# Counting of the root-product and update-transpose semaphores in the two relational layers' per-pair stages

A Trainium2 kernel in raw Bass, reviewed for correctness before it was run.

## The reference

~~~python
import numpy as np
import jax
import jax.numpy as jnp
def _softmax(x, axis=-1):
    return jax.nn.softmax(x, axis=axis)
def _gelu(x):
    return jax.nn.gelu(x, approximate=True)
def _silu(x):
    return jax.nn.silu(x)
def _sigmoid(x):
    return jax.nn.sigmoid(x)
def _layernorm(x, axis=-1, eps=1e-05):
    m = jnp.mean(x, axis=axis, keepdims=True)
    v = jnp.var(x, axis=axis, keepdims=True)
    return (x - m) / jnp.sqrt(v + eps)
def _scatter_add(tgt, idx, src, axis=0):
    return tgt.at[idx].add(src)
def _segment_sum(src, seg, n):
    return jax.ops.segment_sum(src, seg, n)
kernel_name = 'mk_gnn_preln_d2_gnn_r8_ecd1c1'
def setup_inputs(seed: int=0):
    np.random.seed(seed)
    _w = jnp.asarray
    def _rec_inputs():
        import jax
        import jax.numpy as jnp
        _gk = jax.random.key(seed)
        x = -0.0006008 + 1.001 * jax.random.normal(jax.random.fold_in(_gk, 1), (6250, 128), jnp.float32)
        src = jax.random.randint(jax.random.fold_in(_gk, 2), (100000,), 0, 6250, jnp.int32)
        dst = jnp.minimum((6250 * jax.random.uniform(jax.random.fold_in(_gk, 3), (100000,)) ** 2.0).astype(jnp.int32), 49999)
        _o = jnp.argsort(dst, stable=True)
        src = src[_o]
        dst = dst[_o]
        edge_attr_10 = jax.random.uniform(jax.random.fold_in(_gk, 12), (100000, 10), jnp.float32, 0.0, 1)
        edge_attr_4 = 0.00109026 + 0.999989 * jax.random.normal(jax.random.fold_in(_gk, 13), (100000, 4), jnp.float32)
        edge_type_4 = jax.random.randint(jax.random.fold_in(_gk, 15), (100000,), 0, 4, jnp.int32)
        edge_weight = jax.random.uniform(jax.random.fold_in(_gk, 16), (100000,), jnp.float32, 0.0, 0.999996)
        return (x, src, dst, edge_attr_10, edge_attr_4, edge_type_4, edge_weight)
    x, src, dst, edge_attr_10, edge_attr_4, edge_type_4, edge_weight = _rec_inputs()
    def _L0_gnn_setup():
        import jax, jax.numpy as jnp
        import numpy as np
        NUM_RELATIONS = 4
        N_NODES = 2500
        N_EDGES = 40000
        F_IN = 128
        HID = 128
        EMB = 128
        def _rgcn_conv(x, src, dst, edge_type, edge_weight, W, root, bias):
            xj = x[src]
            m = jnp.zeros((xj.shape[0], W.shape[2]), dtype=x.dtype)
            for r in range(W.shape[0]):
                mask = (edge_type == r).astype(x.dtype)[:, None]
                m = m + mask * (xj @ W[r])
            m = m * edge_weight[:, None]
            out = jax.ops.segment_sum(m, dst, num_segments=x.shape[0])
            return out + x @ root + bias
        key = jax.random.key(seed)
        ks = jax.random.split(key, 10)
        return {'x': jax.random.normal(ks[0], (N_NODES, F_IN), dtype=jnp.float32), 'edge_index': jax.random.randint(ks[1], (2, N_EDGES), 0, N_NODES, dtype=jnp.int64 if jax.config.jax_enable_x64 else jnp.int32).astype(jnp.int32), 'edge_type': jax.random.randint(ks[2], (N_EDGES,), 0, NUM_RELATIONS).astype(jnp.int32), 'edge_weight': jax.random.uniform(ks[3], (N_EDGES,), dtype=jnp.float32), 'W1': jax.random.normal(ks[4], (NUM_RELATIONS, F_IN, HID), dtype=jnp.float32) * 0.05, 'root1': jax.random.normal(ks[5], (F_IN, HID), dtype=jnp.float32) * 0.05, 'b1': jax.random.normal(ks[6], (HID,), dtype=jnp.float32) * 0.05, 'W2': jax.random.normal(ks[7], (NUM_RELATIONS, HID, EMB), dtype=jnp.float32) * 0.05, 'root2': jax.random.normal(ks[8], (HID, EMB), dtype=jnp.float32) * 0.05, 'b2': jax.random.normal(ks[9], (EMB,), dtype=jnp.float32) * 0.05}
    _L0_gnn_all = _L0_gnn_setup()
    _L0_gnn_in = {k: v for k, v in _L0_gnn_all.items() if k in ('W1', 'root1', 'b1', 'W2', 'root2', 'b2')}
    del _L0_gnn_all
    def _L1_gnn_setup():
        import jax, jax.numpy as jnp
        import numpy as np
        N = 6250
        E = 100000
        MUL = 32
        NB = 10
        RN = 100
        NUM_NEIGHBORS = 16
        INV_SQRT3 = 1.0 / np.sqrt(3.0).astype(np.float32)
        def _lin_irreps(x0, x1, W0, W1):
            fan = x0.shape[-1]
            y0 = x0 @ W0 / jnp.sqrt(jnp.asarray(fan, x0.dtype))
            y1 = jnp.einsum('num,uw->nwm', x1, W1) / jnp.sqrt(jnp.asarray(x1.shape[1], x1.dtype))
            return (y0, y1)
        key = jax.random.key(seed)
        ks = jax.random.split(key, 13)
        x = jax.random.normal(ks[0], (N, MUL * 4), jnp.float32)
        edge_src = jax.random.randint(ks[1], (E,), 0, N, dtype=jnp.int32)
        edge_dst = jax.random.randint(ks[2], (E,), 0, N, dtype=jnp.int32)
        edge_attr = jax.random.normal(ks[3], (E, 4), jnp.float32)
        edge_length_embedded = jax.random.uniform(ks[4], (E, NB), dtype=jnp.float32)
        W_si_0e = jax.random.normal(ks[5], (MUL, MUL), jnp.float32)
        W_si_1o = jax.random.normal(ks[6], (MUL, MUL), jnp.float32)
        W_l1_0e = jax.random.normal(ks[7], (MUL, MUL), jnp.float32)
        W_l1_1o = jax.random.normal(ks[8], (MUL, MUL), jnp.float32)
        W_fc1 = jax.random.normal(ks[9], (NB, RN), jnp.float32)
        W_fc2 = jax.random.normal(ks[10], (RN, 4 * MUL), jnp.float32)
        W_l2_0e = jax.random.normal(ks[11], (2 * MUL, MUL), jnp.float32)
        W_l2_1o = jax.random.normal(ks[12], (2 * MUL, MUL), jnp.float32)
        return dict(x=x, edge_src=edge_src, edge_dst=edge_dst, edge_attr=edge_attr, edge_length_embedded=edge_length_embedded, W_si_0e=W_si_0e, W_si_1o=W_si_1o, W_l1_0e=W_l1_0e, W_l1_1o=W_l1_1o, W_fc1=W_fc1, W_fc2=W_fc2, W_l2_0e=W_l2_0e, W_l2_1o=W_l2_1o)
    _L1_gnn_all = _L1_gnn_setup()
    _L1_gnn_in = {k: v for k, v in _L1_gnn_all.items() if k in ('W_si_0e', 'W_si_1o', 'W_l1_0e', 'W_l1_1o', 'W_fc1', 'W_fc2', 'W_l2_0e', 'W_l2_1o')}
    del _L1_gnn_all
    return {'x': x, 'src': src, 'dst': dst, 'edge_attr_10': edge_attr_10, 'edge_attr_4': edge_attr_4, 'edge_type_4': edge_type_4, 'edge_weight': edge_weight, 'L0_gnn_W1': _L0_gnn_in['W1'], 'L0_gnn_root1': _L0_gnn_in['root1'], 'L0_gnn_b1': _L0_gnn_in['b1'], 'L0_gnn_W2': _L0_gnn_in['W2'], 'L0_gnn_root2': _L0_gnn_in['root2'], 'L0_gnn_b2': _L0_gnn_in['b2'], 'L1_gnn_W_si_0e': _L1_gnn_in['W_si_0e'], 'L1_gnn_W_si_1o': _L1_gnn_in['W_si_1o'], 'L1_gnn_W_l1_0e': _L1_gnn_in['W_l1_0e'], 'L1_gnn_W_l1_1o': _L1_gnn_in['W_l1_1o'], 'L1_gnn_W_fc1': _L1_gnn_in['W_fc1'], 'L1_gnn_W_fc2': _L1_gnn_in['W_fc2'], 'L1_gnn_W_l2_0e': _L1_gnn_in['W_l2_0e'], 'L1_gnn_W_l2_1o': _L1_gnn_in['W_l2_1o']}
def reference(x, src, dst, edge_attr_10, edge_attr_4, edge_type_4, edge_weight, L0_gnn_W1, L0_gnn_root1, L0_gnn_b1, L0_gnn_W2, L0_gnn_root2, L0_gnn_b2, L1_gnn_W_si_0e, L1_gnn_W_si_1o, L1_gnn_W_l1_0e, L1_gnn_W_l1_1o, L1_gnn_W_fc1, L1_gnn_W_fc2, L1_gnn_W_l2_0e, L1_gnn_W_l2_1o):
    import jax
    import jax.numpy as jnp
    def _L0_gnn_ref(x, edge_index, edge_type, edge_weight, W1, root1, b1, W2, root2, b2):
        import jax, jax.numpy as jnp
        import numpy as np
        NUM_RELATIONS = 4
        N_NODES = 2500
        N_EDGES = 40000
        F_IN = 128
        HID = 128
        EMB = 128
        def _rgcn_conv(x, src, dst, edge_type, edge_weight, W, root, bias):
            xj = x[src]
            m = jnp.zeros((xj.shape[0], W.shape[2]), dtype=x.dtype)
            for r in range(W.shape[0]):
                mask = (edge_type == r).astype(x.dtype)[:, None]
                m = m + mask * (xj @ W[r])
            m = m * edge_weight[:, None]
            out = jax.ops.segment_sum(m, dst, num_segments=x.shape[0])
            return out + x @ root + bias
        src, dst = (edge_index[0], edge_index[1])
        ew = (edge_weight - edge_weight.min()) / (edge_weight.max() - edge_weight.min() + 1e-08)
        h = jax.nn.relu(_rgcn_conv(x, src, dst, edge_type, ew, W1, root1, b1))
        h = _rgcn_conv(h, src, dst, edge_type, ew, W2, root2, b2)
        return h
    def _L1_gnn_ref(x, edge_src, edge_dst, edge_attr, edge_length_embedded, W_si_0e, W_si_1o, W_l1_0e, W_l1_1o, W_fc1, W_fc2, W_l2_0e, W_l2_1o):
        import jax, jax.numpy as jnp
        import numpy as np
        N = 6250
        E = 100000
        MUL = 32
        NB = 10
        RN = 100
        NUM_NEIGHBORS = 16
        INV_SQRT3 = 1.0 / np.sqrt(3.0).astype(np.float32)
        def _lin_irreps(x0, x1, W0, W1):
            fan = x0.shape[-1]
            y0 = x0 @ W0 / jnp.sqrt(jnp.asarray(fan, x0.dtype))
            y1 = jnp.einsum('num,uw->nwm', x1, W1) / jnp.sqrt(jnp.asarray(x1.shape[1], x1.dtype))
            return (y0, y1)
        n = x.shape[0]
        x0 = x[:, :MUL]
        x1 = x[:, MUL:].reshape(n, MUL, 3)
        h = jax.nn.relu(edge_length_embedded @ W_fc1 / jnp.sqrt(jnp.float32(NB)))
        w = h @ W_fc2 / jnp.sqrt(jnp.float32(RN))
        wA, wB, wC, wD = (w[:, :MUL], w[:, MUL:2 * MUL], w[:, 2 * MUL:3 * MUL], w[:, 3 * MUL:])
        si0, si1 = _lin_irreps(x0, x1, W_si_0e, W_si_1o)
        y0, y1 = _lin_irreps(x0, x1, W_l1_0e, W_l1_1o)
        g0 = y0[edge_src]
        g1 = y1[edge_src]
        sh0 = edge_attr[:, 0]
        sh1 = edge_attr[:, 1:4]
        outA = wA * g0 * sh0[:, None]
        outB = wB[:, :, None] * g0[:, :, None] * sh1[:, None, :]
        outC = wC[:, :, None] * g1 * sh0[:, None, None]
        outD = wD * jnp.einsum('eum,em->eu', g1, sh1) * INV_SQRT3
        seg = lambda v: jax.ops.segment_sum(v, edge_dst, num_segments=n)
        inv_sqrt_nn = 1.0 / jnp.sqrt(jnp.float32(NUM_NEIGHBORS))
        mid0 = jnp.concatenate([seg(outA), seg(outD)], axis=1) * inv_sqrt_nn
        mid1 = jnp.concatenate([seg(outB), seg(outC)], axis=1) * inv_sqrt_nn
        o0, o1 = _lin_irreps(mid0, mid1, W_l2_0e, W_l2_1o)
        out0 = si0 + 0.5 * o0
        out1 = si1 + 0.5 * o1
        return jnp.concatenate([out0, out1.reshape(n, MUL * 3)], axis=1)
    edge_index = jnp.stack([src, dst])
    h = jnp.maximum(_layernorm(x, axis=-1), 0.0)
    x = x + _L0_gnn_ref(h, edge_index, edge_type_4, edge_weight, L0_gnn_W1, L0_gnn_root1, L0_gnn_b1, L0_gnn_W2, L0_gnn_root2, L0_gnn_b2)
    h = jnp.maximum(_layernorm(x, axis=-1), 0.0)
    x = x + _L1_gnn_ref(h, src, dst, edge_attr_4, edge_attr_10, L1_gnn_W_si_0e, L1_gnn_W_si_1o, L1_gnn_W_l1_0e, L1_gnn_W_l1_1o, L1_gnn_W_fc1, L1_gnn_W_fc2, L1_gnn_W_l2_0e, L1_gnn_W_l2_1o)
    return x
_drawn_inputs = setup_inputs
def setup_inputs(seed=0):
    import zlib
    import numpy as np
    out = dict(_drawn_inputs(seed))
    spreads = {}
    factors = {'edge_attr_10': 3.465,
     'L0_gnn_b2': 3.709,
     'L1_gnn_W_l1_1o': 2.852,
     'L1_gnn_W_l2_0e': 3.013}
    for name, (base, spread) in spreads.items():
        noise = np.random.default_rng([zlib.crc32(name.encode()), seed]).standard_normal(out[name].shape)
        drawn = base * np.exp(spread * noise) if base else spread * noise
        out[name] = jnp.asarray(drawn.astype(out[name].dtype))
    for name, factor in factors.items():
        out[name] = (out[name] * factor).astype(out[name].dtype)
    return out
~~~

## The kernel before

This version passed the check below.

Parts that the change does not touch are left out, as marked.

~~~python
from contextlib import ExitStack
import numpy as np
import concourse.bass as bass
from concourse import mybir
P = 128
N = 6250
E = 100000
F = 128
R = 4
MUL = 32
G4 = 4
NBAS = 10
RN = 100
EPS = 1e-5
ST_TILES = 4
ST_EDGES = ST_TILES * P
BODY = 4
BODY_TILES = BODY * ST_TILES
WINDOW = P
NODE_STS = -(-N // P)
FAST_BODIES = -(-(-(-E // ST_EDGES)) // BODY)
GEN_BODIES = -(-(E // ST_EDGES + 1 + NODE_STS) // BODY)
FAST_STS = FAST_BODIES * BODY
GEN_STS = GEN_BODIES * BODY
AHEAD = 4
IN_TILES = (FAST_STS + AHEAD) * ST_TILES
ALL_STS = GEN_STS + AHEAD
ALL_TILES = ALL_STS * ST_TILES
E_TILES = -(-E // P)
NO_NODE = 8191
FAR = 4.0e6
PREP = 4
NODE_BLOCKS = -(-(NODE_STS * P + WINDOW) // (PREP * P)) * PREP
NODES = NODE_BLOCKS * P
PREP_STEPS = NODE_BLOCKS // PREP
OUT_STEPS = (N // P) // PREP
X_FIRST = 3 * PREP
OUT_REST = N - OUT_STEPS * PREP * P
PAIR = 2
PAIR_COLS = PAIR * P
PAIRS = -(-NODE_STS // PAIR)
LAG = 26
TAIL = FAST_BODIES - LAG
BODY_LOG = BODY.bit_length() - 1
SRC, DST, TYP, EW, SH = 0, 1, 2, 3, 4
FIELDS = 8
ROW = FIELDS + NBAS
ST_P = FAST_STS // 2
def build(nc, d):
    f32, i32 = mybir.dt.float32, mybir.dt.int32
    ALU, ACT, AX = mybir.AluOpType, mybir.ActivationFunctionType, mybir.AxisListType
    IDX = bass.IndirectOffsetOnAxis
    ds = bass.ds
    table_rel = [nc.dram_tensor(f"table_rel{n}", [rows * R, F], f32).ap()
                 for n, rows in enumerate((NODES, PAIRS * PAIR_COLS))]
    table_y = nc.dram_tensor("table_y", [PAIRS * PAIR_COLS, F], f32).ap()
    basis_t = nc.dram_tensor("basis_t", [NBAS, ALL_TILES * P], f32).ap()
    rows_d = nc.dram_tensor("rows_d", [ALL_TILES * P, ROW], f32).ap()
    w0_d = nc.dram_tensor("w0_d", [1, FAST_STS], f32).ap()
    wide_d = nc.dram_tensor("wide_d", [1, FAST_STS], f32).ap()
    ctx = ExitStack()
    with ctx:
        def sb(name, shape, dt=f32):
            return ctx.enter_context(nc.sbuf_tensor(name, shape, dt))
        def sem(name):
            return ctx.enter_context(nc.semaphore(name))
        X = sb("X", [P, NODE_BLOCKS, F])
        ACC = sb("ACC", [P, 2, NODES])
        BN = sb("BN", [P, NODE_BLOCKS, 6])
        MOM = sb("MOM", [P, 5, NODE_BLOCKS])
        DEV = sb("DEV", [P, 2, NODE_BLOCKS])
        RDEV = sb("RDEV", [P, NODE_BLOCKS])
        SHIFT = sb("SHIFT", [P, NODE_BLOCKS])
        RW = sb("RW", [P, 2, PREP, F])
        SUMS = sb("SUMS", [P, PAIR_COLS])
        H = sb("H", [P, PAIR_COLS])
        TB = sb("TB", [P, 2, PREP, R * F])
        V = sb("V", [P, FIELDS, ALL_TILES])
        W0B = sb("W0B", [P, ALL_STS])
        W0I = sb("W0I", [1, ALL_STS + 4], i32)
        NBR = sb("NBR", [1, 2], i32)
        MINMAX = sb("MINMAX", [P, 4])
        MMALL = sb("MMALL", [P, 4])
        WST = sb("WST", [ST_P, 5, 2])
        LEASTI = sb("LEASTI", [ST_P, 2], i32)
        LEAST = sb("LEAST", [ST_P, 2])
        WIDE = sb("WIDE", [1, FAST_STS + 4])
        WREL = sb("WREL", [F, 2, R * F])
        ROOT = sb("ROOT", [F, 2, F])
        BIAS = sb("BIAS", [F, 2])
        BD = sb("BD", [P, 4, F])
        BDN = sb("BDN", [P, 4, F])
        FC1 = sb("FC1", [NBAS, RN])
        FC2 = sb("FC2", [RN, F])
        IDENT = sb("IDENT", [P, P])
        IOTAI = sb("IOTAI", [P, P], i32)
        IOTA = sb("IOTA", [P, P])
        STAGE = sb("STAGE", [P, BODY, ST_TILES], i32)
        GT = sb("GT", [P, BODY_TILES, F])
        OH = sb("OH", [P, 2, ST_TILES, WINDOW])
        GS = sb("GS", [P, 2, ST_TILES, F])
        MSG = TB[:, :, 0:ST_TILES, 0:2 * F].rearrange("p s v (h f) -> p s v h f", f=F)
        DOT = sb("DOT", [P, ST_TILES, 3, MUL])
        DSUM = sb("DSUM", [P, 2, ST_TILES, MUL])
        WBG = sb("WBG", [P, ST_TILES, MUL])
        EA = sb("EA", [NBAS, BODY, ST_EDGES])
        HR = sb("HR", [RN, 2, ST_EDGES])
        PS = ctx.enter_context(nc.psum_tensor("PS", [P, 8, 512], f32))
        B_OUT, B_HID, B_W = 0, 2, 4
        B_UP, B_TR, B_TAB = 2, 3, 4
        B_ROOT = 6
        NS = NODE_STS
        SOME = 4
# ... lines 114 to 119 left out
        FILL_TILES = ALL_TILES // 16
        FILL = carve(ROW * FILL_TILES).rearrange("p (t f) -> p t f", f=ROW)
        BLK, TMPE = carve(E_TILES), carve(E_TILES)
        ONES, LOWER = carve(P), carve(P)
        SMALL = carve(8 * NS).rearrange("p (k n) -> p k n", n=NS)
        assert max(at, ALL_TILES * SOME, 4 * ST_EDGES) <= NODES
        DSTS = ACC[0:ST_P, 0, 0:2 * ST_EDGES].rearrange("p (k e) -> p k e", k=2)
        DSTM = ACC[0:ST_P, 0, 2 * ST_EDGES:4 * ST_EDGES].rearrange("p (k e) -> p k e", k=2)
        BLKI = sb("BLKI", [P, E_TILES], i32)[:, :]
        SLOTI = sb("SLOTI", [P, ALL_STS], i32)[:, :]
        SLOT = sb("SLOT", [P, ALL_STS])[:, :]
        EROW = sb("EROW", [P, ROW])[:, :]
        SMALLI = sb("SMALLI", [P, NS], i32)[:, :]
        POSI = sb("POSI", [P, 1], i32)[:, :]
# ... lines 134 to 183 left out
        s_zero = [sem(f"sums_zeroed{h}") for h in range(2)]
        r_mm = [sem(f"root_product{n}") for n in range(3)]
        r_ev = [sem(f"root_copied{n}") for n in range(3)]
        staged = [sem(f"indices_staged{n}") for n in range(3)]
# ... lines 188 to 197 left out
        d_step = sem("product_steps")
        x_mm = sem("update_transposed")
        x_ev = sem("update_added")
        f_mm = sem("final_product")
# ... lines 202 to 231 left out
        def settle(e):
            e.sem_inc(s_settled, 1)
        @block.sync
        def _(sp):
            for n in range(3):
                sp.sem_inc(t_free[n], 2)
            x_v = d["x"].rearrange("(b p) f -> p b f", p=P)
            def load_x(k, b):
# ... lines 240 to 264 left out
            def table_out(n, width, dst):
# ... lines 266 to 271 left out
                with sp.Fori(0, PREP_STEPS // 2) as j:
                    for q in range(2):
                        store(j * 2 + 1 + q, 1 - q)
                        sp.wait_ge(t_out[n][q], j * 16 + 16)
                        sp.sem_inc(t_free[n], 1)
            relations = [t.rearrange("(n r) f -> n (r f)", r=R) for t in table_rel]
            table_out(0, R * F, relations[0])
# ... lines 279 to 304 left out
            def blocks_out(n, width, dst):
# ... lines 306 to 310 left out
                with sp.Fori(0, PAIRS // 2) as j:
                    for q in range(2):
                        store(j * 2 + 1 + q, 1 - q)
                        sp.wait_ge(t_out[n][q], j * 16 + 16)
                        sp.sem_inc(t_free[n], 1)
            blocks_out(1, R * F, relations[1])
            blocks_out(2, F, table_y)
# ... lines 318 to 335 left out
        def _(pool):
# ... lines 337 to 355 left out
            with pool.If(nb > FAST_BODIES):
# ... lines 357 to 363 left out
                pool.wait_ge(g_filled, 16 * 16)
                pool.sem_inc(g_free, 1)
                with pool.Fori(0, E_TILES) as t:
                    pool.wait_ge(g_row, t + 1)
# ... lines 368 to 372 left out
                    pool.wait_ge(g_scat, t * 16 + 16)
                    pool.sem_inc(g_free, 1)
            def gathers(n, table):
                stores = PREP_STEPS if n == 0 else PAIRS
# ... lines 377 to 396 left out
        def _(v):
# ... lines 398 to 433 left out
            def root_copies():
                with v.Fori(0, PREP_STEPS) as i:
                    v.wait_ge(r_mm[0], i + 1)
                    nc.vector.tensor_scalar(ACC[:, 0, step_cols(i)],
                                            PS[:, ds(B_TAB + i % 4, 1), :].rearrange("p o n -> p (o n)"),
                                            BIAS[:, 0:1], None, ALU.add).then_inc(r_ev[0], 1)
                v.wait_ge(r_ev[0], PREP_STEPS + 4)
            v.sem_inc(t_ev[0][1], 2)
            for n in range(3):
                v.sem_inc(add_done[n], 2)
                v.sem_inc(r_ev[n], 1 if n else 4)
            v.sem_inc(x_ev, 1)
            v.sem_inc(prod_done, 2)
            v.sem_inc(f_add, 2)
            v.wait_ge(s_x[0], 16)
            for i in range(2):
# ... lines 450 to 488 left out
            with v.If(nb > FAST_BODIES):
# ... lines 490 to 505 left out
                v.wait_ge(g_tot, 1)
                glink(nc.vector.tensor_scalar(SMALLI, PS[:, B_OUT, 0:NS], float(ST_EDGES - 1), None, ALU.add))
                shift = ST_EDGES.bit_length() - 1
                glink(nc.vector.tensor_single_scalar(SMALLI, SMALLI, shift, ALU.arith_shift_right))
                glink(nc.vector.tensor_single_scalar(SMALLI, SMALLI, shift, ALU.arith_shift_left))
                glink(nc.vector.tensor_copy(SMALL[:, 1, 1:NS], SMALLI[:, 0:NS - 1]))
                cur, step = 1, 1
                while step < NS:
                    glink(nc.vector.tensor_copy(SMALL[:, 3 - cur, 0:step], SMALL[:, cur, 0:step]))
                    glink(nc.vector.tensor_tensor(SMALL[:, 3 - cur, step:NS], SMALL[:, cur, step:NS],
                                                  SMALL[:, cur, 0:NS - step], ALU.add))
                    cur, step = 3 - cur, step * 2
                NEXT = SMALL[:, 3, :]
                glink(nc.vector.tensor_copy(NEXT, SMALL[:, cur, :]))
                v.wait_ge(g_const, 1)
                glink(nc.vector.tensor_copy(SLOT, SLOTI))
                glink(nc.vector.memset(W0B[:, :], 0.0))
                done = count[g_v.name]
                with v.Fori(1, NS) as b:
                    nc.vector.scalar_tensor_tensor(W0B[:, :], SLOT, SMALL[:, cur, ds(b, 1)], W0B[:, :],
                                                   ALU.is_ge, ALU.add).then_inc(g_v, 1)
                    v.wait_ge(g_v, b + done)
                count[g_v.name] += NS - 1
                glink(nc.vector.tensor_scalar(W0B[:, :], W0B[:, :], float(P), None, ALU.mult))
                HOT, AT, ATHOT, POS = (SMALL[:, k, :] for k in range(4, 8))
                done = count[g_v.name]
                with v.Fori(0, E_TILES) as t:
                    nc.vector.tensor_scalar(HOT, IOTA[:, 0:NS], BLK[:, ds(t, 1)], None,
                                            ALU.is_equal).then_inc(g_hot, 1)
                    v.wait_ge(g_free, t + 1)
                    nc.vector.tensor_scalar(POS[:, 1:2], V[:, DST, ds(t, 1)], float(N), FAR,
                                            ALU.is_ge, ALU.mult)
                    v.wait_ge(g_hot, t + 1)
                    v.wait_ge(g_rank, t + 1)
                    nc.vector.tensor_tensor(AT, PS[:, B_OUT, 0:NS], NEXT, ALU.add).then_inc(g_v, 1)
                    v.wait_ge(g_v, t * 4 + done + 1)
                    nc.vector.tensor_tensor(ATHOT, AT, HOT, ALU.mult).then_inc(g_v, 1)
                    v.wait_ge(g_v, t * 4 + done + 2)
                    nc.vector.reduce_sum(POS[:, 0:1], ATHOT, AX.X).then_inc(g_v, 1)
                    nc.vector.tensor_tensor(NEXT, NEXT, PS[:, B_OUT, 64:64 + NS], ALU.add).then_inc(g_v, 1)
                    v.wait_ge(g_v, t * 4 + done + 4)
                    nc.vector.tensor_copy(EROW[:, 0:FIELDS], V[:, :, ds(t, 1)].rearrange("p f o -> p (f o)"))
                    nc.vector.tensor_tensor(POSI, POS[:, 0:1], POS[:, 1:2], ALU.add).then_inc(g_row, 1)
                count[g_v.name] += 4 * E_TILES
                for k in range(FIELDS // SOME):
                    v.wait_ge(g_land, 16 * k + 16)
                    nc.vector.tensor_copy(V[:, k * SOME:(k + 1) * SOME, :].rearrange("p f t -> p t f"), land
                                          ).then_inc(g_taken, 1)
                v.wait_ge(g_taken, FIELDS // SOME)
            v.wait_ge(s_const, 4)
            nc.vector.scalar_tensor_tensor(V[:, TYP, :], V[:, SRC, :], float(R), V[:, TYP, :],
                                           ALU.mult, ALU.add).then_inc(s_edges, 1)
            dst4 = V[:, DST, :].rearrange("p (s v) -> p s v", v=ST_TILES)
            nc.vector.tensor_tensor(dst4, dst4, W0B[:, :].unsqueeze(2).to_broadcast([P, ALL_STS, ST_TILES]),
                                    ALU.subtract)
            nc.vector.tensor_copy(W0I[:, 1:1 + ALL_STS], W0B[0:1, :])
            v.wait_ge(s_mmall, 1)
            link(nc.vector.tensor_tensor(MMALL[:, 2:3], MMALL[:, 0:1], MMALL[:, 1:2], ALU.add))
            link(nc.vector.tensor_scalar(MMALL[:, 2:3], MMALL[:, 2:3], 1e-8, None, ALU.add))
            link(nc.vector.reciprocal(MMALL[:, 3:4], MMALL[:, 2:3]))
            link(nc.vector.tensor_scalar(V[:, EW, :], V[:, EW, :], MMALL[:, 1:2], MMALL[:, 3:4],
                                         ALU.add, ALU.mult))
            offs = [v.alloc_register(f"window_{s}") for s in range(BODY)]
            def window_at(s):
                return v.snap(offs[s], min_val=0, max_val=NODES - WINDOW)
            def add_sums(n, half, at, bank, k):
                v.wait_ge(msg_done[n], k + 2)
                v.wait_ge(add_done[n], k + 2)
                acc = ACC[:, half, ds(at, WINDOW)] if n < 2 else ACC[:, :, ds(at, WINDOW)]
                cols = WINDOW if n < 2 else 2 * WINDOW
                sums = PS[:, B_OUT + bank, 0:cols]
                if n == 2:
                    sums = sums.rearrange("p (h w) -> p h w", h=2)
                nc.vector.tensor_tensor(acc, acc, sums, ALU.add).then_inc(add_done[n], 1)
            def no_stages(s, b, i):
                pass
            def table_1_stages(s, b, i=None):
                if s == 1:
                    v.wait_ge(r_mm[1], b + 1)
                    nc.vector.tensor_scalar(ACC[:, 1, pair_cols(b)], PS[:, B_ROOT, 0:PAIR_COLS], BIAS[:, 1:2], None,
                                            ALU.add).then_inc(r_ev[1], 1)
            def table_2_stages(s, b, i=None):
                x1 = X[:, ds(b * PAIR, PAIR), :]
                def rows(bank):
                    return PS[:, bank, 0:PAIR_COLS].rearrange("p (c f) -> p c f", f=F)
                if s == 1:
                    v.wait_ge(x_mm, b + 1)
                    nc.vector.tensor_tensor(x1, x1, rows(B_UP), ALU.add).then_inc(x_ev, 1)
                    v.wait_ge(x_ev, b + 2)
                    settle(v)
                    statistics(1, b, PAIR)
                    scale_and_shift(1, b, PAIR)
                if s == 3:
                    v.wait_ge(r_mm[2], b + 1)
                    nc.vector.tensor_tensor(x1, x1, rows(B_ROOT), ALU.add).then_inc(r_ev[2], 1)
            def windows(i):
                v.load(offs, W0I[0:1, ds(i * BODY, BODY)])
                return [window_at(s) for s in range(BODY)]
            def rgcn(n, stages):
                link(nc.vector.memset(PS[:, B_OUT + 1, :], 0.0))
                def body(i):
                    at = windows(i)
                    def supertile(s):
                        k = i * BODY + s
                        v.wait_ge(msg_done[n], k + 1)
                        for j in range(ST_TILES):
                            t = ds(i * BODY_TILES + s * ST_TILES + j, 1)
                            last = nc.vector.tensor_scalar(OH[:, s % 2, j, :], IOTA[:, :], V[:, DST, t],
                                                           V[:, EW, t], ALU.is_equal, ALU.mult)
                        last.then_inc(oh_ready[n], 1)
                        add_sums(n, n, at[s], (s + 1) % 2, k)
                    return supertile
                edge_loop(v, nb, body, stages)
                v.load([offs[0]], W0I[0:1, ds(nb * BODY, 1)])
                add_sums(n, n, window_at(0), 1, nb * BODY)
                with v.Fori(tail, PAIRS) as b:
                    for s in range(BODY):
                        stages(s, b)
            def conv():
                with v.Fori(0, nb) as i:
                    v.load(offs, W0I[0:1, ds(i * BODY, BODY)])
                    at = [window_at(s) for s in range(BODY)]
                    for s in range(BODY):
                        k = i * BODY + s
                        t = ds(i * BODY_TILES + s * ST_TILES, ST_TILES)
                        four = [P, ST_TILES, 3, MUL]
                        g = GT[:, s * ST_TILES:(s + 1) * ST_TILES, :].rearrange("p v (g u) -> p v g u", u=MUL)
                        gs = GS[:, s % 2, :, :].rearrange("p v (g u) -> p v g u", u=MUL)
                        w = PS[:, B_W + s % 2, :].rearrange("p (v g u) -> p v g u", v=ST_TILES, u=MUL)
                        msg = MSG[:, s % 2].rearrange("p v h (g u) -> p v h g u", u=MUL)
                        sh1 = V[:, SH + 1:SH + 4, t].rearrange("p m v -> p v m").unsqueeze(3).to_broadcast(four)
                        v.wait_ge(msg_done[2], k + 1)
                        v.wait_ge(prod_done, k + 2)
                        nc.vector.tensor_tensor(OH[:, s % 2, :, :],
                                                IOTA[:, :].unsqueeze(1).to_broadcast([P, ST_TILES, WINDOW]),
                                                V[:, DST, t].unsqueeze(2).to_broadcast([P, ST_TILES, WINDOW]),
                                                ALU.is_equal)
                        v.wait_ge(gs_done, k + 1)
                        nc.vector.tensor_tensor(DOT[:, :, :, :], g[:, :, 1:4, :], sh1, ALU.mult).then_inc(d_step, 1)
                        v.wait_ge(fc2_done, k + 3)
                        nc.vector.tensor_tensor(WBG[:, :, :], w[:, :, 1, :], g[:, :, 0, :], ALU.mult
                                                ).then_inc(d_step, 1)
                        v.wait_ge(d_step, k * 4 + 1)
                        nc.vector.tensor_tensor(DSUM[:, 0, :, :], DOT[:, :, 0, :], DOT[:, :, 1, :], ALU.add
                                                ).then_inc(d_step, 1)
                        nc.vector.tensor_tensor(msg[:, :, 0, 0, :], w[:, :, 0, :], gs[:, :, 0, :], ALU.mult)
                        v.wait_ge(d_step, k * 4 + 3)
                        nc.vector.tensor_tensor(DSUM[:, 1, :, :], DSUM[:, 0, :, :], DOT[:, :, 2, :], ALU.add
                                                ).then_inc(d_step, 1)
                        nc.vector.tensor_tensor(msg[:, :, 1, 1:4, :], w[:, :, 2, :].unsqueeze(2).to_broadcast(four),
                                                gs[:, :, 1:4, :], ALU.mult)
                        nc.vector.tensor_tensor(msg[:, :, 0, 1:4, :], WBG[:, :, :].unsqueeze(2).to_broadcast(four),
                                                sh1, ALU.mult)
                        v.wait_ge(d_step, k * 4 + 4)
                        nc.vector.tensor_tensor(msg[:, :, 1, 0, :], w[:, :, 3, :], DSUM[:, 1, :, :], ALU.mult
                                                ).then_inc(prod_done, 1)
                        add_sums(2, None, at[s], (s + 1) % 2, k)
                v.load([offs[0]], W0I[0:1, ds(nb * BODY, 1)])
                add_sums(2, None, window_at(0), 1, nb * BODY)
            v.wait_ge(s_w, 8 * 16)
            root_copies()
            v.wait_ge(s_bd, 16 * 16)
            nc.vector.tensor_scalar(BD[:, 0:2, :], BD[:, 0:2, :], float(MUL) ** -0.5, None, ALU.mult)
            link(nc.vector.tensor_scalar(BD[:, 2:4, :], BD[:, 2:4, :],
                                         0.5 * float(2 * MUL) ** -0.5 * 16.0 ** -0.5 * float(RN) ** -0.5,
                                         None, ALU.mult))
            link(nc.vector.tensor_scalar(BD[0:MUL, 3, 0:MUL], BD[0:MUL, 3, 0:MUL], 3.0 ** -0.5, None, ALU.mult))
            nc.vector.tensor_copy(BDN[:, :, 0:MUL], BD[:, :, 0:MUL])
            for m in range(3):
                last = nc.vector.tensor_copy(BDN[:, :, MUL:F].rearrange("p k (u m) -> p k u m", m=3)[:, :, :, m],
                                             BD[:, :, MUL * (m + 1):MUL * (m + 2)])
            last.then_inc(s_bdn, 1)
            rgcn(0, table_1_stages)
            rgcn(1, table_2_stages)
            for h in range(2):
                v.wait_ge(s_zero[h], 1 + h)
            link(nc.vector.memset(PS[:, B_OUT + 1, :], 0.0))
            conv()
            with v.Fori(0, PREP_STEPS) as i:
                v.wait_ge(f_mm, i + 1)
                x4 = X[:, ds(i * PREP, PREP), :]
                nc.vector.tensor_tensor(x4, x4, PS[:, ds(B_TAB + i % 2, 1), :].rearrange("p o (c f) -> p (o c) f", f=F),
                                        ALU.add).then_inc(f_add, 1)
        @block.scalar
        def _(act):
            for n in range(3):
                act.sem_inc(t_ev[n][0], 1 if n else 2)
            def roots(n, i, blocks=PREP):
                act.wait_ge(s_agg[n], i + 1)
                b = ds(i * blocks, blocks)
                nc.scalar.activation(DEV[:, 1, b], DEV[:, 0, b], ACT.Sqrt).then_inc(s_dev[n], 1)
            def norm(b, row):
                return nc.scalar.activation(row, X[:, b, :].rearrange("p o f -> p (o f)"), ACT.Relu,
                                            scale=RDEV[:, b], bias=SHIFT[:, b])
            def norms(i):
                act.wait_ge(s_stat[0], i + 1)
                act.wait_ge(tp_mm[0], i + 1)
                for c in range(PREP):
                    last = norm(ds(i * PREP + c, 1), RW[:, ds(i % 2, 1), c, :].rearrange("p o f -> p (o f)"))
                last.then_inc(s_norm[0], 1)
            def columns(i):
                act.wait_ge(tp_mm[0], i + 3)
                nc.scalar.activation(ACC[:, 1, step_cols(i)], PS[:, B_TR, :], ACT.Copy).then_inc(ht_ready[0], 1)
            def table_copies(i):
                for c in (0, 2):
                    act.wait_ge(t_mm[0], i * PREP + c + 1)
                    act.wait_ge(t_free[0], i + 1)
                    nc.scalar.activation(TB[:, ds(i % 2, 1), c, :].rearrange("p o f -> p (o f)"),
                                         PS[:, B_TAB + c, :], ACT.Copy).then_inc(t_ev[0][0], 1)
            def table_copy(n, b):
                act.wait_ge(t_mm[n], b + 1)
                act.wait_ge(t_free[n], b + 1)
                slot = ds(b % 2, 1)
                if n == 1:
                    rows, banks = TB[:, slot, 0:PAIR, :], PS[:, B_TAB:B_TAB + PAIR, :]
                else:
                    rows = TB[:, slot, 0:PAIR, 0:F]
                    banks = PS[:, B_TAB, 0:PAIR_COLS].rearrange("p (c f) -> p c f", f=F)
                nc.scalar.activation(rows.rearrange("p o c f -> p (o c) f"), banks, ACT.Copy).then_inc(t_ev[n][0], 1)
            def sums_added(n, i):
                act.wait_ge(add_done[n], (nb if i is None else i) * BODY + 3)
            def table_1_stages(s, b, i=None):
                if s == 0:
                    sums_added(0, i)
                    act.wait_ge(r_mm[1], b)
                    nc.scalar.activation(H[:, :], ACC[:, 0, pair_cols(b)], ACT.Relu).then_inc(ht_ready[1], 1)
                if s == 1:
                    table_copy(1, b)
            def table_2_stages(s, b, i=None):
                if s == 0:
                    sums_added(1, i)
                    act.wait_ge(x_mm, b)
                    nc.scalar.activation(SUMS[:, :], ACC[:, 1, pair_cols(b)], ACT.Copy).then_inc(s_sum, 1)
                if s == 1:
                    roots(1, b, PAIR)
                    act.wait_ge(s_stat[1], b + 1)
                    for c in range(PAIR):
                        last = norm(ds(b * PAIR + c, 1), RW[:, 0, c, :])
                    last.then_inc(s_norm[1], 1)
                if s == 2:
                    act.wait_ge(tp_mm[1], b + 1)
                    nc.scalar.activation(H[:, :], PS[:, B_TR, 0:PAIR_COLS], ACT.Copy).then_inc(ht_ready[2], 1)
                if s == 3:
                    table_copy(2, b)
            def stage(n, slot, tiles):
                field = TYP if n < 2 else SRC
                nc.scalar.activation(STAGE[:, slot, :], V[:, field, tiles], ACT.Copy).then_inc(staged[n], 1)
            def stage_ahead(n, i, s):
                act.wait_ge(msg_done[n], i * BODY + s + 2)
                stage(n, (s + 3) % BODY, ds(i * BODY_TILES + (s + 3) * ST_TILES, ST_TILES))
            roots(0, 0)
            norms(0)
            columns(0)
            roots(0, 1)
            norms(1)
            with act.Fori(0, PREP_STEPS - 2) as i:
                roots(0, i + 2)
                columns(i + 1)
                norms(i + 2)
                table_copies(i)
            columns(PREP_STEPS - 1)
            for i in (PREP_STEPS - 2, PREP_STEPS - 1):
                table_copies(i)
            nb = bodies(act)
            tail = first_after(act)
            def first_stages(n):
                if n:
                    act.wait_ge(staged[n - 1], nb * BODY + 3)
                for s in range(3):
                    stage(n, s, slice(s * ST_TILES, (s + 1) * ST_TILES))
            def rgcn(n, stages):
                def body(i):
                    return lambda s: stage_ahead(n, i, s)
                first_stages(n)
                edge_loop(act, nb, body, stages)
                with act.Fori(tail, PAIRS) as b:
                    for s in range(BODY):
                        stages(s, b)
            act.wait_ge(s_edges, 1)
            rgcn(0, table_1_stages)
            rgcn(1, table_2_stages)
            first_stages(2)
            def relu(slot, k):
                act.wait_ge(fc1_done, k + 1)
                nc.scalar.activation(HR[:, slot, :], PS[0:RN, B_HID + slot, :], ACT.Relu,
                                     scale=float(NBAS) ** -0.5).then_inc(relu_done, 1)
            relu(0, 0)
            with act.Fori(0, nb) as i:
                for s in range(BODY):
                    k = i * BODY + s
                    act.wait_ge(fc2_done, k + 2)
                    relu((s + 1) % 2, k + 1)
                    act.wait_ge(prod_done, k + 1)
                    for j in range(ST_TILES):
                        act.wait_ge(gathered[s * ST_TILES + j], (i + nb * 2 + 1) * 16)
                        last = nc.scalar.activation(GS[:, s % 2, j, :], GT[:, s * ST_TILES + j, :], ACT.Copy,
                                                    scale=V[:, SH, ds(i * BODY_TILES + s * ST_TILES + j, 1)])
                    last.then_inc(gs_done, 1)
                    stage_ahead(2, i, s)
        @block.tensor
        def _(pe):
            for n in range(3):
                pe.sem_inc(msg_done[n], 2)
            pe.sem_inc(tp_mm[0], 2)
            pe.sem_inc(fc2_done, 2)
            def cols(b, n=1):
                return slice(b * P, (b + n) * P)
            def transposed_rows(i):
                pe.wait_ge(s_norm[0], i + 1)
                if i:
                    pe.wait_ge(ht_ready[0], i)
                for c in range(PREP):
                    last = nc.tensor.transpose(PS[:, B_TR, c * P:(c + 1) * P], RW[:, i % 2, c, :], IDENT[:, :])
                last.then_inc(tp_mm[0], 1)
            def table_products(i):
                pe.wait_ge(ht_ready[0], i + 1)
                for c in range(PREP):
                    pe.wait_ge(t_ev[0][c % 2], i * 2 + c // 2 + 1)
                    nc.tensor.matmul(PS[:, B_TAB + c, :], ACC[:, 1, cols(i * PREP + c)], WREL[:, 0, :],
                                     start=True, stop=True).then_inc(t_mm[0], 1)
            def root_products():
                for e in range(2):
                    pe.wait_ge(t_ev[0][e], PREP_STEPS * 2 + 2)
                for i in range(PREP_STEPS):
                    pe.wait_ge(r_ev[0], i + 1)
                    nc.tensor.matmul(PS[:, B_TAB + i % 4, :], ROOT[:, 0, :], ACC[:, 1, cols(i * PREP, PREP)],
                                     start=True, stop=True).then_inc(r_mm[0], 1)
            def table_1_stages(s, b, i=None):
                if s == 0:
                    pe.wait_ge(ht_ready[1], b + 1)
                    pe.wait_ge(t_ev[1][0], b + 1)
                    for c in range(PAIR):
                        last = nc.tensor.matmul(PS[:, B_TAB + c, :], H[:, cols(c)], WREL[:, 1, :],
                                                start=True, stop=True)
                    last.then_inc(t_mm[1], 1)
                    pe.wait_ge(r_ev[1], b + 1)
                    nc.tensor.matmul(PS[:, B_ROOT, 0:PAIR_COLS], ROOT[:, 1, :], H[:, :], start=True,
                                     stop=True).then_inc(r_mm[1], 1)
            def table_2_stages(s, b, i=None):
                if s == 0:
                    pe.wait_ge(s_sum, b + 1)
                    pe.wait_ge(x_ev, b + 1)
                    settle(pe)
                    for c in range(PAIR):
                        last = nc.tensor.transpose(PS[:, B_UP, cols(c)], SUMS[:, cols(c)], IDENT[:, :])
                    last.then_inc(x_mm, 1)
                if s == 1:
                    pe.wait_ge(s_norm[1], b + 1)
                    settle(pe)
                    for c in range(PAIR):
                        last = nc.tensor.transpose(PS[:, B_TR, cols(c)], RW[:, 0, c, :], IDENT[:, :])
                    last.then_inc(tp_mm[1], 1)
                if s == 2:
                    pe.wait_ge(ht_ready[2], b + 1)
                    pe.wait_ge(t_ev[2][0], b + 1)
                    for c in range(PAIR):
                        last = nc.tensor.matmul(PS[:, B_TAB, cols(c)], H[:, cols(c)], BD[:, 0, :],
                                                start=True, stop=True)
                    last.then_inc(t_mm[2], 1)
                    pe.wait_ge(r_ev[2], b + 1)
                    for c in range(PAIR):
                        last = nc.tensor.matmul(PS[:, B_ROOT, cols(c)], H[:, cols(c)], BDN[:, 1, :],
                                                start=True, stop=True)
                    last.then_inc(r_mm[2], 1)
            def rgcn(n, stages):
                def body(i):
                    def supertile(s):
                        k = i * BODY + s
                        pe.wait_ge(oh_ready[n], k + 1)
                        pe.wait_ge(add_done[n], k + 2)
                        for j in range(ST_TILES):
                            pe.wait_ge(gathered[s * ST_TILES + j], (i + nb * n + 1) * 16)
                            last = nc.tensor.matmul(PS[:, B_OUT + s % 2, 0:WINDOW], GT[:, s * ST_TILES + j, :],
                                                    OH[:, s % 2, j, :], start=j == 0, stop=j == ST_TILES - 1)
                        last.then_inc(msg_done[n], 1)
                    return supertile
                edge_loop(pe, nb, body, stages)
                with pe.Fori(tail, PAIRS) as b:
                    for s in range(BODY):
                        stages(s, b)
            pe.wait_ge(s_const, 4)
            pe.wait_ge(s_w, 8 * 16)
            transposed_rows(0)
# ... lines 889 to 948 left out
def kernel(**a):
# ... lines 950 to 973 left out
    d = {n: nc.dram_tensor(f"in_{n}", x.shape, mybir.dt.from_np(x.dtype), kind="ExternalInput").ap()
         for n, x in arrays.items()}
    d["out"] = nc.dram_tensor("out_x", (N, F), mybir.dt.float32, kind="ExternalOutput").ap()
# ... lines 977 to 980 left out
~~~

## The change

The per-pair stages that run behind the edge loops use `r_mm[1]` and `x_mm` both to publish a PSUM result to Vector and to tell Scalar that `H` or `SUMS` may be rewritten. The change gives each of the two semaphores one starting credit on the Tensor engine and raises every wait on them by one. Scalar's first-trip wait then asks for 1 instead of 0, in the same style as `tp_mm[0]`, `msg_done` and `fc2_done`. The order of the work is meant to stay as it was.

~~~diff
--- before.py
+++ after.py
@@ -580,17 +580,17 @@
             def no_stages(s, b, i):
                 pass
             def table_1_stages(s, b, i=None):
                 if s == 1:
-                    v.wait_ge(r_mm[1], b + 1)
+                    v.wait_ge(r_mm[1], b + 2)
                     nc.vector.tensor_scalar(ACC[:, 1, pair_cols(b)], PS[:, B_ROOT, 0:PAIR_COLS], BIAS[:, 1:2], None,
                                             ALU.add).then_inc(r_ev[1], 1)
             def table_2_stages(s, b, i=None):
                 x1 = X[:, ds(b * PAIR, PAIR), :]
                 def rows(bank):
                     return PS[:, bank, 0:PAIR_COLS].rearrange("p (c f) -> p c f", f=F)
                 if s == 1:
-                    v.wait_ge(x_mm, b + 1)
+                    v.wait_ge(x_mm, b + 2)
                     nc.vector.tensor_tensor(x1, x1, rows(B_UP), ALU.add).then_inc(x_ev, 1)
                     v.wait_ge(x_ev, b + 2)
                     settle(v)
                     statistics(1, b, PAIR)
@@ -726,16 +726,16 @@
                 act.wait_ge(add_done[n], (nb if i is None else i) * BODY + 3)
             def table_1_stages(s, b, i=None):
                 if s == 0:
                     sums_added(0, i)
-                    act.wait_ge(r_mm[1], b)
+                    act.wait_ge(r_mm[1], b + 1)
                     nc.scalar.activation(H[:, :], ACC[:, 0, pair_cols(b)], ACT.Relu).then_inc(ht_ready[1], 1)
                 if s == 1:
                     table_copy(1, b)
             def table_2_stages(s, b, i=None):
                 if s == 0:
                     sums_added(1, i)
-                    act.wait_ge(x_mm, b)
+                    act.wait_ge(x_mm, b + 1)
                     nc.scalar.activation(SUMS[:, :], ACC[:, 1, pair_cols(b)], ACT.Copy).then_inc(s_sum, 1)
                 if s == 1:
                     roots(1, b, PAIR)
                     act.wait_ge(s_stat[1], b + 1)
@@ -806,8 +806,10 @@
         def _(pe):
             for n in range(3):
                 pe.sem_inc(msg_done[n], 2)
             pe.sem_inc(tp_mm[0], 2)
+            pe.sem_inc(r_mm[1], 1)
+            pe.sem_inc(x_mm, 1)
             pe.sem_inc(fc2_done, 2)
             def cols(b, n=1):
                 return slice(b * P, (b + n) * P)
             def transposed_rows(i):
~~~

## The check

The check is the build for the chip, then a run in the instruction-level simulator with its race detector on. The run must end, and the outputs must be finite and agree with the reference within bounds. The ways it can end:

A. it passes
B. a data race: two accesses to the same memory (SBUF, PSUM or DRAM) that nothing orders, a PSUM bank conflict among them
C. a semaphore race: a wait that different increments can meet, or an increment or clear that is not ordered with a wait and can change what the wait sees
D. deadlock or hang: instructions wait on each other for ever, whether the build finds the cycle, the simulator stops, or the run times out
E. NaN or inf turns up in an output or on the way
F. wrong values: finite, but they differ from the reference by more than the check allows
G. a read of memory that was never written or still holds another tile's data, or an access out of bounds
H. the build refuses the kernel: no space, an operand or instruction that the hardware rules do not allow, or a check of the builder such as low-precision accumulation
I. the chip stops the program with an error

## The review, before the run

**Sizes.** `NODE_STS` is 49, so `PAIRS` is 25. `FAST_BODIES` is 49, so `TAIL` is 23. On the fast path, pairs 0 to 22 run inside the edge loop and pairs 23 and 24 in `Fori(tail, PAIRS)`. Each pair gives one increment of `r_mm[1]` in layer 0 and one of `x_mm` in layer 1. With the new credit both run from 1 to 26.

**`r_mm[1]`, publishing.** The root matmul into `PS[:, B_ROOT, 0:PAIR_COLS]` carries `.then_inc(r_mm[1], 1)`. After pair b the count is 1 + (b + 1) = b + 2, which is what Vector now asks with `v.wait_ge(r_mm[1], b + 2)`. The credit alone cannot satisfy pair 0, because that wait needs 2. The bank's reuse is held by `pe.wait_ge(r_ev[1], b + 1)` against Vector's starting credit of 1, which is unchanged.

**`r_mm[1]`, reuse of `H`.** Scalar waits for b + 1 before writing `H` for pair b, so b root products have completed. The table matmuls read the same `H` just before the root matmul on the same engine, and matmuls complete in program order. The count therefore covers both readers. At b = 0 the credit meets the wait, and `H` has no earlier reader in the visible code.

**`x_mm`, publishing.** The second transpose of each pair increments it, so it reads b + 2 after pair b. Vector waits for b + 2 before adding `rows(B_UP)` to `X`. PE may overwrite `B_UP` only after `x_ev` reaches b + 1, where `x_ev` starts at 1. Vector's own `v.wait_ge(x_ev, b + 2)` already used the shifted form and is untouched.

**`x_mm`, reuse of `SUMS`.** Scalar waits for b + 1, so the transposes of pair b − 1 have read `SUMS`. This is the old condition with one added to both sides.

**Semaphore races.** The new `pe.sem_inc` calls stand at the head of the Tensor block, before any wait there. All visible increments of the two semaphores come from PE. Scalar's wait for 1 at pair 0 can be met only by the credit: the first root matmul needs `ht_ready[1]` from the Scalar instruction behind that wait. `x_mm` works the same way through `s_sum`. A sequencer credit followed by engine increments is the form `pe.sem_inc(tp_mm[0], 2)` already had in the passing version.

**Deadlock.** The credits depend on nothing. Each later wait on Scalar names a count that the previous pair's PE work reaches, and each wait on Vector a count that the same pair's PE work reaches. The last waits are 26 on Vector and 25 on Scalar, against a final 26. The tail's `sums_added(n, None)` needs nb·4 + 3, which is a credit of 2 plus nb·4 + 1 adds, and is unchanged.

**Other `r_mm` members.** `r_mm[0]` and `r_mm[2]` get no credit, and their Vector waits (`i + 1`, `b + 1`) stay at the old counts. The credit names index 1 only, so nothing is shifted by mistake.

**`H` in layer 1.** It is rewritten after `tp_mm[1]` reaches b + 1. That transpose comes after all earlier readers of `H` in PE order, so this path does not use the shifted counts.

**Registers and build.** Vector now needs b + 2 in layer 0 where it needed b + 1. In layer 1 both forms already existed. Scalar no longer needs the bare b for these waits. No tensor, access pattern, dtype or semaphore is added.

**Numerics and memory.** No operand or arithmetic changes, and no buffer is read earlier than before.

**Least trusted place.** A wait on `r_mm[1]` or `x_mm` in code that is not shown would now be met one pair early. The zeroing of `ACC` behind `s_zero`, or the rest of the Tensor block, would be the candidates. The natural guards for `ACC` are `ht_ready[1]` and `s_sum`, which mark Scalar's reads of it. `B_UP` and `B_ROOT` are released by `x_ev` and `r_ev`. A hidden wait on either changed semaphore is therefore unlikely.

Chances: A 0.89, B 0.04, C 0.03, D 0.01, E 0.002, F 0.015, G 0.003, H 0.008, I 0.002.

Forecast: A

## The result

The version passed the check.

## Which parts matter

Each of these was run through the same check:

- the change without its part at lines 584 to 584 (from `v.wait_ge(r_mm[1], b + 1)`) of the kernel before: failed with a data race ("PsumBankConflict: PSUM bank conflict (core 0): DVE READ(PS) and the earlier PE WRITE(PS) both use PSUM bank 6, partitions 0-31, and nothing orders them: the earlier instruction is PE instruction #540 and engine DVE is only synchronized with PE instructions through #537. Two engines may not access one 2048-byte PSUM bank within the same 32-partition quadrant at the same time, reads included and whether or not their bytes overlap (here partitions 0-127 on PE and 0-127 on DVE): the bank is one single-ported RAM per partition and the hardware does not arbitr")
- the change without its part at lines 592 to 592 (from `v.wait_ge(x_mm, b + 1)`) of the kernel before: failed with a data race ("PsumBankConflict: PSUM bank conflict (core 0): DVE READ(PS) and the earlier PE WRITE(PS) both use PSUM bank 2, partitions 0-31, and nothing orders them: the earlier instruction is PE instruction #1398 and engine DVE is only synchronized with PE instructions through #1396. Two engines may not access one 2048-byte PSUM bank within the same 32-partition quadrant at the same time, reads included and whether or not their bytes overlap (here partitions 0-127 on PE and 0-127 on DVE): the bank is one single-ported RAM per partition and the hardware does not arbi")
- the change without its part at lines 730 to 730 (from `act.wait_ge(r_mm[1], b)`) of the kernel before: failed with a data race ("RaceCondition: Single-core race (core 0) / WRITE(H) without proper synchronization with prior op READ(H) which is PE instruction #973, but this WRITE is only synchronized with PE instructions through #972. / Prior Instruction I-4882 :  PE Matmult wait:S[root_copied1]>=R[PE_tmp_4875] out=[dt.float32@PS_set+3072:[[4096, 128], [1, 256]]] in=[dt.float32@H_set:[[256, 128], [1, 256]], dt.float32@ROOT_set+128:[[256, 128], [1, 128]]] start_tensor_calc=True stop_tensor_calc=True tile_size=(128, 128) tile_position=(0, 0)  update:S[root_product1]++1")

## Why

The change moves two semaphores by one on both sides. PE adds one starting credit to `r_mm[1]` and one to `x_mm`, and the two waits on each, one on Vector and one on Scalar, rise by one. Every printed wait asks for the same PE work as before.

**Root product to Vector.** After pair b the count of `r_mm[1]` is 1 + (b + 1) = b + 2, and Vector asks `v.wait_ge(r_mm[1], b + 2)` before it reads `PS[:, B_ROOT, 0:PAIR_COLS]`. With the old `b + 1` the credit pays for one product that need not have run, and Vector may read one pair early. The run with that part left out failed so: "DVE READ(PS) and the earlier PE WRITE(PS) both use PSUM bank 6". Bank 6 is `B_ROOT`.

**Update transpose to Vector.** `x_mm` also reaches b + 2 after the second transpose of pair b. The run that kept `v.wait_ge(x_mm, b + 1)` ended in the same kind of conflict on bank 2, which is `B_UP`.

**Rewriting `H` in layer 0.** Scalar waits for `r_mm[1]` at b + 1, which is the credit plus the products of pairs 0 to b − 1. With the old `b`, the wait at pair 1 asks for 1 and the credit alone meets it. The run without this part failed on "WRITE(H) without proper synchronization with prior op READ(H)". The prior instruction reads `H_set` and `ROOT_set` and updates `S[root_product1]`, so it is the root product. Scalar was synchronized through the instruction before it. That fits `act.wait_ge(t_mm[n], b + 1)` in `table_copy`, which covers the table products but not the root product behind them. Inside the edge loop `sums_added(0, i)` appears to give this order as well: the Vector add it waits for comes after Vector's own wait for the previous pair's root product. The instruction numbers agree. The code places #540 at pair 0's root product, and each later body has 19 PE instructions, so #973 is the root product of pair 23, the first pair of `Fori(tail, PAIRS)`. There `sums_added` asks the same count for pairs 23 and 24, so the `r_mm[1]` wait is needed before `H` is written for pair 24.

**Rewriting `SUMS` in layer 1.** Scalar's wait on `x_mm` is now b + 1, so the transposes of pair b − 1 are done. The printed code orders this a second time. In stage 2 of the previous pair Scalar waits for `tp_mm[1]`, whose transposes follow the `SUMS` transposes on PE. Keeping the old `b` there was not run, and by this reading it might be harmless.

**The credits.** `pe.sem_inc(r_mm[1], 1)` and `pe.sem_inc(x_mm, 1)` stand at the head of the Tensor block. Without the first, Scalar at pair 0 would stand at `act.wait_ge(r_mm[1], b + 1)`, ahead of its write of `H`. PE would stand at `pe.wait_ge(ht_ready[1], b + 1)`, ahead of the root product. Scalar would wait for that product's increment and PE for the increment that follows Scalar's write, so neither would move. `x_mm` and `s_sum` form the same pair. Neither case was run.

**Ends of the loops.** `PAIRS` is 25, so both semaphores end at 26. Vector's last wait is 26 and Scalar's is 25, so no wait asks for more than arrives.

**What stays open.** The runs do not test the credits or Scalar's `x_mm` wait. They also do not show which semaphore orders the lines left out; the pass of the whole version shows only that nothing there was upset.

## On a chip

No chip run is shown, so agreement on hardware stays open. The Trainium skill's PSUM page says a sequencer-only increment may fire before earlier engine work completes; by the code that does no harm here, because the two credits publish no data and the counts that release data ride on the matmuls and transposes themselves.

## The review in hindsight

The forecast was right. The deciding step was to write the count after pair b as "1 + (b + 1) = b + 2" and set it against Vector's raised wait, noting that "The credit alone cannot satisfy pair 0". The same was done for `x_mm` and for Scalar's b + 1 on `H`. The three runs with a part left out failed on the two banks and the buffer that those paragraphs name.

One point was thinner than it looked. Under `SUMS` the review credits the `x_mm` wait alone. It did not notice that Scalar's `act.wait_ge(tp_mm[1], b + 1)` in stage 2 already places the next write of `SUMS` behind the same transposes. It also did not see that `sums_added` orders the rewriting of `H` inside the edge loop, so that the failure without the raised wait came in the tail. That does not affect the forecast, but it separates a wait that is needed, the one on `H` in the tail, from waits that may only repeat an order already there.

## What to carry to other kernels

When a starting credit is added to a semaphore and the order of the work is to stay, list every wait on it on every engine and raise each one; a wait left at its old count can be met one trip early. Here, in the three runs made, one missed wait gave a PSUM bank conflict or an overwrite of an operand that nothing ordered after its read. For each wait, write the count after trip b next to the number it asks for, and try the first trips and any trips run after the main loop, where the credit can stand in for work not yet done and another wait may no longer give the order.
